# A change to a kernel

A Trainium2 kernel in raw Bass. Each change is traced through the code before it is run; then its result is given, and at the end why.

## The inputs

From the reference program:

~~~python
kernel_name = 'mk_adaln_attn_ffn_d1_seqx_r4_589c89'
~~~

The reference program's inputs, by name, type and shape:

~~~text
x: float32 [8, 512, 256]
fside_16xSxS_0: float32 [16, 512, 512]
cond_64: float32 [8, 64]
mask_BxS_bk0: bool [8, 512]
L0_cond_g_in: float32 [256]
L0_cond_null_attn_bias: float32 [16]
L0_cond_Wq: float32 [256, 1024]
L0_cond_Wkv: float32 [256, 128]
L0_cond_Wo: float32 [1024, 256]
L0_cond_g_out: float32 [256]
L0_attn_Wq: float32 [256, 256]
L0_attn_bq: float32 [256]
L0_attn_Wdown: float32 [256, 64]
L0_attn_bdown: float32 [64]
L0_attn_Wup: float32 [64, 512]
L0_attn_bup: float32 [512]
L0_attn_Wout: float32 [256, 256]
L0_attn_bout: float32 [256]
L0_cond2_wt: float32 [8, 256]
L0_cond2_wg: float32 [8, 64]
L0_cond2_w_gate: float32 [8, 256, 128]
L0_cond2_w_up: float32 [8, 256, 128]
L0_cond2_w_down: float32 [8, 128, 256]
L0_cond2_sw_gate: float32 [256, 256]
L0_cond2_sw_up: float32 [256, 256]
L0_cond2_sw_down: float32 [256, 256]
L0_ffn_in_proj_w: float32 [768, 256]
L0_ffn_in_proj_b: float32 [768]
L0_ffn_out_proj_w: float32 [256, 256]
L0_ffn_out_proj_b: float32 [256]
L0_ffn_ln1_g: float32 [256]
L0_ffn_ln1_b: float32 [256]
L0_ffn_ln2_g: float32 [256]
L0_ffn_ln2_b: float32 [256]
L0_ffn_w_group: float32 [256, 4]
L0_ffn_b_group: float32 [4]
L0_ffn_w_expert: float32 [4, 256, 2]
L0_ffn_b_expert: float32 [4, 2]
L0_ffn_w1: float32 [8, 256, 512]
L0_ffn_b1: float32 [8, 512]
L0_ffn_w2: float32 [8, 512, 256]
L0_ffn_b2: float32 [8, 256]
~~~

## The kernel

This version passes the check below. Parts that the changes do not touch are left out, as marked.

~~~python
from contextlib import ExitStack
import numpy as np
import concourse.bass as bass
from concourse import mybir
F32 = mybir.dt.float32
F32R = mybir.dt.float32r
I32 = mybir.dt.int32
U8 = mybir.dt.uint8
BF16 = mybir.dt.bfloat16
ALU = mybir.AluOpType
ACT = mybir.ActivationFunctionType
AX = mybir.AxisListType.X
P = 128
NB = 8
S = 512
NT = 4
D = 256
H = 16
DH = 64
NN = NB * NT
# ... lines 21 to 38 left out
class Counts:
# ... lines 40 to 53 left out
    def did(self, name, *key):
        step = 16 if name[:2] in ("d_", "i_") else 1
        if not self.real:
            if name not in self.sem:
                self.begin(name)
            assert name not in self.over, name
            i = self.sem[name][0]
            self.count[i] += step
            assert key not in self.value[name], (name, key)
            self.value[name][key] = self.count[i]
        return self.sem[name][1], step
    def mark(self):
        self.landed.append([(name, *list(v)[-1]) for name, v in self.value.items() if name[:2] in ("d_", "i_")])
    def retire(self, last, kept=()):
        for name in list(self.sem):
            if name not in self.over and self.born[name] <= last and not name.startswith(kept):
                self.over.add(name)
                self.idle[name[:2] == "i_"].append(self.sem[name])
# ... lines 72 to 74 left out
    def wait_ge(self, *conds):
        if not self.c.real:
            return
        want = {}
        flat = list(conds)
        while flat:
            x = flat.pop(0)
            if isinstance(x, list):
                flat = x + flat
            elif x is not None:
                i, sem = self.c.sem[x[0]]
                v = self.c.value[x[0]][x[1:]]
                if v > max(self.seen.get(i, 0), want.get(i, (0, 0))[0]):
                    want[i] = (v, sem)
        for i, (v, sem) in want.items():
            self.e.wait_ge(sem, v)
            self.seen[i] = v
class Cell:
    def __init__(self, ap, *over):
        self.ap, self.over = ap, list(over)
class Use:
    def __init__(self, i, cell):
        self.i, self.ap, self.room = i, cell.ap, cell.over
class Ring:
    def __init__(self, cells):
        self.cells = [c if isinstance(c, Cell) else Cell(c) for c in cells]
        self.n, self.taken = 0, {}
    def take(self, key, *over):
        if key not in self.taken:
            i = self.n % len(self.cells)
            self.n += 1
            self.taken[key] = Use(i, self.cells[i])
            self.cells[i].over = list(over)
        return self.taken[key]
    def of(self, key):
        return self.taken[key] if key in self.taken else Use(0, self.cells[0])
# ... lines 111 to 115 left out
        at = (self.pos + 31) // 32 * 32
        self.pos = at + size
        assert self.pos <= self.end, (name, self.pos, self.end)
        return self.nc.alloc_sbuf_tensor_at(name, list(shape), dt, offset=at)
# ... lines 120 to 128 left out
def at(name, *key):
    return (name, *key)
def merge(*streams):
    done, out = [0] * len(streams), []
# ... lines 133 to 138 left out
    for g, _ in streams:
# ... lines 140 to 142 left out
def weave(*streams):
    done = [0] * len(streams)
# ... lines 145 to 202 left out
def order_one():
# ... lines 204 to 207 left out
    def step(m):
        new, old, done = m < last, 1 <= m <= last, 2 <= m <= last + 1
# ... lines 210 to 250 left out
    sb, top = Arena(nc, k.base, k.split), Arena(nc, k.split, k.hi)
# ... lines 252 to 300 left out
    k.ob.cells[0].over = [at("nvwo_mm", 0)]
# ... lines 302 to 308 left out
        if step in ("hs", "hv"):
# ... lines 310 to 317 left out
def ln_tiles(sb, tag, n):
    return [dict(st=sb(f"{tag}st{i}", [P, NT, 6]), mv=sb(f"{tag}mv{i}", [P, NT, 2]),
                 ve=sb(f"{tag}ve{i}", [P, NT]), rs=sb(f"{tag}rs{i}", [P, NT])) for i in range(n)]
def sync_one(k, sp, w):
    ins, did = k.ins, k.c.did
# ... lines 323 to 325 left out
    def once(name, dst, src):
        sp.dma_start(dst, src).then_inc(*did("d_" + name, 0))
    once("ident", cols(k.ident), ins["c_ident"])
    sp.dma_start(cols(k.xin), xv[0]).then_inc(*did("d_xin", 0))
    once("gin", cols(k.gin), ins["g_in"])
    once("wq", cols(k.wq), ins["cond_wq"].rearrange("(c p) n -> p c n", p=P))
    for j in range(2):
        sp.dma_start(k.wk[:, :, j, :], wkv[:, :, 0:DH]).then_inc(*did("d_wk", j))
# ... lines 334 to 336 left out
    for j in range(2):
        sp.dma_start(k.nv[DH * j:DH * j + DH, :], nvc).then_inc(*did("d_nv", j))
# ... lines 339 to 344 left out
    sp.dma_start(k.wup[0:DH, :], ins["attn_wup"]).then_inc(*did("d_wup", 0))
    sp.dma_start(k.wup[DH:DH + 1, :], ins["attn_bup"].rearrange("(o n) -> o n", o=1)).then_inc(*did("d_wup", 1))
# ... lines 347 to 349 left out
def sync_one_steps(k, sp, w, order):
    ins, did = k.ins, k.c.did
    xv = ins["x"].rearrange("b (t p) d -> b p t d", p=P)
    for step, *key in order:
        if step == "keys":
            b = key[0]
            if b + 1 < NB:
                w.wait_ge(at("turn_x", b, 0), at("turn_x", b, 1))
                sp.dma_start(cols(k.xin), xv[b + 1]).then_inc(*did("d_xin", b + 1))
            m8 = k.mrow.of(b)
            w.wait_ge(m8.room)
            sp.dma_start(m8.ap[:, :], ins["mask"][b:b + 1, :].bitcast(U8).broadcast_to([P, S])).then_inc(*did(f"d_mrow{b % 2}", b))
        elif step == "turn_o":
# ... lines 363 to 365 left out
            sp.dma_start(x.ap[:, :], ins["x"][b, t * P:(t + 1) * P, :]).then_inc(*did(f"d_xr{t % 2}", b, t))
        elif step == "x1":
            b, t = key
            w.wait_ge(at("x1", b, t))
            sp.dma_start(k.x1d[b * NT + t], x1_tile(k, b, t)).then_inc(*did(f"d_x1_{t % 2}", b, t))
def tensor_one(k, pe, w, order):
    did, ident = k.c.did, k.ident
    for step, *key in order:
# ... lines 374 to 516 left out
        elif step == "x1":
            b, t = key
            m = k.rM.take(("x1", b, t), at("x1", b, t))
            ot = k.oT.of((b, t))
# ... lines 521 to 524 left out
def vector_one(k, dv, w, order):
    did = k.c.did
    rM, rS = k.rM, k.rS
    for step, *key in order:
# ... lines 529 to 553 left out
        elif step == "keys":
# ... lines 555 to 557 left out
            dv.tensor_scalar(mn.ap[:, :], m8.ap[:, :], 1.0, -NEG, ALU.subtract, ALU.mult).then_inc(*did("maskm", b))
        elif step == "vals":
# ... lines 560 to 565 left out
            dv.scalar_tensor_tensor(sn.ap[:, :, :], m.ap[:, 256:256 + NT * H], -1.0, k.nb[:, :, :], ALU.mult, ALU.subtract).then_inc(*did("snl", b))
# ... lines 567 to 604 left out
        elif step == "norm_o":
# ... lines 606 to 610 left out
            for j in range(2):
                dv.tensor_scalar(k.hn[:, 2 * u + j, :], k.acc[u][:, j * D:(j + 1) * D], n["mv"][:, j, 0:1], n["rs"][:, j:j + 1],
                                 ALU.subtract, ALU.mult).then_inc(*did("norm_o", b, 2 * u + j))
# ... lines 614 to 618 left out
        elif step in ("hs", "hv"):
# ... lines 620 to 624 left out
        elif step == "hs_soft":
# ... lines 626 to 632 left out
            dv.tensor_tensor(s3, s3, sm.ap[:, 0, :].unsqueeze(2).broadcast_to([P, H, H]), ALU.subtract).then_inc(*did("hs_d", b, t))
# ... lines 634 to 651 left out
def ln_stats(k, dv, w, tag, key, n, srcs):
    did = k.c.did
    for i, s in enumerate(srcs):
        dv.bn_stats(n["st"][:, i, :], s).then_inc(*did(tag + "_st", *key, i))
    for i in range(len(srcs)):
        w.wait_ge(at(tag + "_st", *key, i))
        dv.bn_aggr(n["mv"][:, i, :], n["st"][:, i, :]).then_inc(*did(tag + "_ag", *key, i))
    w.wait_ge(at(tag + "_ag", *key, len(srcs) - 1))
    dv.tensor_scalar(n["ve"][:, 0:len(srcs)], n["mv"][:, 0:len(srcs), 1], EPS, None, ALU.add).then_inc(*did(tag + "_ve", *key))
# ... lines 661 to 695 left out
def scalar_one(k, ac, w, order):
    did = k.c.did
    rM, rS = k.rM, k.rS
    for step, *key in order:
# ... lines 700 to 704 left out
        elif step == "norm_x":
            b, n = key[0], k.lnx[0]
            w.wait_ge(at("lnx_nm", b))
            for t in range(NT):
                ac.activation(k.xin[:, t, :], k.xin[:, t, :], ACT.Identity, bias=k.nmr[:, t:t + 1],
                              scale=n["rs"][:, t:t + 1]).then_inc(*did("norm_x", b, t))
# ... lines 711 to 716 left out
        elif step == "keys":
# ... lines 718 to 720 left out
            ac.activation(kz.ap[:, :], rM.of(("keys", b)).ap, ACT.Copy).then_inc(*did("kcp", b))
        elif step == "queries":
# ... lines 723 to 725 left out
            ac.activation(q.ap[:, :], rM.of(("queries", b, p)).ap, ACT.Copy, scale=0.125).then_inc(*did("qcp", b, p))
        elif step == "spread":
# ... lines 728 to 730 left out
            ac.activation(r.ap[:, :, :].rearrange("p t (j d) -> p t j d", j=2),
                          k.rcb.of(b).ap[:, 2 * p:2 * p + 2, :].rearrange("p j t -> p t j").unsqueeze(3).broadcast_to([P, NT, 2, DH]),
                          ACT.Copy).then_inc(*did("rcw", b, p))
        elif step == "values":
# ... lines 735 to 737 left out
            ac.activation(r.ap[:, :], rS.of(("R", b, p)).ap, ACT.Copy).then_inc(*did("rsb", b, p))
        elif step == "nulls":
# ... lines 740 to 742 left out
            ac.activation(nulls(pb.ap), of_pair(sn.ap, p), ACT.Copy).then_inc(*did("nulls", b, p))
        elif step == "soft":
# ... lines 745 to 752 left out
            if t == NT - 1:
                pn = k.pnn.take(b, at("pnT_t", b))
                w.wait_ge(at("exp", b, p, NT - 1, 1), pn.room)
                ac.activation(pn.ap[:, 2 * p:2 * p + 2, :].rearrange("p j (a b) -> p j a b", a=2), nulls(pb.ap), ACT.Copy).then_inc(*did("pnn", b, p))
        elif step == "turn_p":
# ... lines 758 to 761 left out
            i = ac.activation(pt.ap[:, KEYCOL[kt]:KEYCOL[kt] + n], m.ap[:, 0:n], ACT.Copy)
            if lot == 1:
                i = ac.activation(pt.ap[:, KEYCOL[3]:KEYCOL[4]], m.ap[:, n:n + P], ACT.Copy)
# ... lines 765 to 777 left out
        elif step == "kv2":
# ... lines 779 to 782 left out
            ac.activation(heads(kv.ap[:, 0, :]), m4[:, :, 0, :], ACT.Copy).then_inc(*did("kv2c", b, t, 0))
            ac.activation(kv.ap[:, 1, :].rearrange("p (d g) -> p g d", g=H), m4[:, :, 1, :], ACT.Copy).then_inc(*did("kv2c", b, t, 1))
# ... lines 785 to 789 left out
        elif step == "turn_o":
            b, t = key
            ot = k.oT.take((b, t), at("wout", b, t))
            w.wait_ge(at("oT_t", b, t), ot.room)
            ac.activation(ot.ap[:, :, :], rM.of(("turn_o", b, t)).ap[:, 0:D].rearrange("p (c k) -> p c k", c=2),
                          ACT.Copy).then_inc(*did("oT", b, t))
def gpsimd_one(k, po, w, order):
    did = k.c.did
    for step, *key in order:
# ... lines 799 to 805 left out
        elif step == "ln_x":
            n = k.lnx[0]
            w.wait_ge(at("lnx_ve", *key), at("mhalf", 0))
            po.tensor_tensor(n["rs"][:, 0:NT], n["ve"][:, 0:NT], k.mhalf[:, 0:NT], ALU.pow).then_inc(*did("lnx_rs", *key))
            w.wait_ge(at("minus", 0))
            po.tensor_tensor(k.nmr[:, :], n["mv"][:, :, 0], k.minus[:, :], ALU.mult).then_inc(*did("lnx_ne", *key))
            w.wait_ge(at("lnx_rs", *key), at("lnx_ne", *key))
            po.tensor_tensor(k.nmr[:, :], k.nmr[:, :], n["rs"][:, 0:NT], ALU.mult).then_inc(*did("lnx_nm", *key))
        elif step == "null":
            n = k.lno[key[1]]
            w.wait_ge(at("lno_ve", *key), at("mhalf", 0))
            po.tensor_tensor(n["rs"][:, 0:2], n["ve"][:, 0:2], k.mhalf[:, 0:2], ALU.pow).then_inc(*did("lno_rs", *key))
        elif step == "clear" and key[0] == 0:
            po.memset(k.zt[:, :], 0.0).then_inc(*did("zero", 0))
        elif step in ("hs", "hv"):
# ... lines 821 to 835 left out
def order_early():
# ... lines 837 to 840 left out
    for n in range(*LOT[0]):
        out.append(("scatter", n))
        if n % 2:
            out.append(("shared", n // 2))
    return out
def order_tail(heads_left):
    early, out, due = order_early(), [("e_weights",)], -6.0
    for x in heads_left:
        out.append(x)
        due += 1.0
        while early and due >= 1.0:
            due -= 1.0
            out.append(early.pop(0))
    return out + early + [("e_load",)]
def order_two():
# ... lines 856 to 858 left out
    for x in routes(1):
        out.append(x)
        if i < 2 * NB + 2 and x[0] in ("r_soft", "r_rank", "r_cnt", "count"):
            out.append(("shared", i))
# ... lines 863 to 866 left out
def setup_two(k, nc, ins):
    sb, low = Arena(nc, k.split, k.hi), Arena(nc, k.base + 17 * 1024, k.split)
# ... lines 869 to 876 left out
    k.before = sb("ew_before", [P, E8, E8])
# ... lines 878 to 894 left out
    k.cum = [[sb(f"e_cum{g}{i}", [P, 2 * (n1 - n0), E8]) for i in range(3)] for g, (n0, n1) in enumerate(LOT)]
# ... lines 896 to 898 left out
    k.more = sb("e_more", [P, E8, 2 * NN])
# ... lines 900 to 911 left out
    k.bank = [Cell(k.ps[:, i, :]) for i in range(8)]
# ... lines 913 to 923 left out
    k.mg1 = at_("mw_g1", [P, D])
    k.mb1 = at_("mw_b1", [P, D])
# ... lines 926 to 929 left out
def sync_two(k, sp, w, order):
    did = k.c.did
    for step, *key in order:
        if step == "shared":
            i = key[0]
            if i >= 3 and i % 2 == 1:
                b = (i - 3) // 2
                w.wait_ge(at("sh_y", b, 1))
                sp.dma_start(k.yd[b * NT:(b + 1) * NT].rearrange("t p d -> p t d"), cols(k.yb.of(b).ap)).then_inc(*did(f"d_yd{b % 2}", b))
        elif step == "expert":
            j = key[0]
            if 0 <= j - 3 < NS_E // 2:
                y = k.eys.of(j - 3)
                w.wait_ge(at("e_yc", j - 3))
                sp.dma_start(k.yed[pairs_of(j - 3), :].rearrange("(u p) d -> p u d", p=P), y.ap[:, :, :]).then_inc(*did(f"d_eys{(j - 3) % 3}", j - 3))
def tensor_two(k, pe, w, order):
    did, ident = k.c.did, k.ident
    for step, *key in order:
# ... lines 948 to 951 left out
        elif step == "r_last":
            k.rR.cells, k.rR.n = [k.bank[0], k.bank[4]], 0
            k.rD.cells, k.rD.n = [k.bank[7], k.bank[0]], 0
# ... lines 955 to 1012 left out
        elif step == "mha_load":
            k.rD.cells, k.rD.n = [k.bank[7], k.bank[2]], 0
# ... lines 1015 to 1055 left out
    did = k.c.did
# ... lines 1057 to 1064 left out
        elif step in ("r_soft", "r_rank", "r_cnt", "r_oh"):
# ... lines 1066 to 1119 left out
def count(k, dv, w, g):
    did = k.c.did
# ... lines 1122 to 1136 left out
    dv.tensor_tensor(exc[:, :, :], inc[:, :, :], mt, ALU.subtract).then_inc(*did("c_exc", g, 0))
# ... lines 1138 to 1156 left out
def slots(k, dv, w):
    did = k.c.did
# ... lines 1159 to 1163 left out
    dv.tensor_tensor(k.more[:, :, :], tot.unsqueeze(2).broadcast_to([P, E8, n]),
                     k.thr[:, 0:n].unsqueeze(1).broadcast_to([P, E8, n]), ALU.is_gt).then_inc(*did("s_tot", 1))
    w.wait_ge(at("s_tot", 1))
    dv.tensor_reduce(nt, k.more[:, :, :], AX, ALU.add).then_inc(*did("s_tot", 2))
    w.wait_ge(at("s_tot", 2))
    dv.tensor_tensor(k.more[:, :, 0:E8], k.before[:, :, :], wide8(nt, E8), ALU.mult).then_inc(*did("s_tot", 3))
    w.wait_ge(at("s_tot", 3))
    dv.tensor_reduce(first, k.more[:, :, 0:E8], AX, ALU.add).then_inc(*did("s_first", 0))
# ... lines 1172 to 1180 left out
    dv.tensor_scalar(te, te, 1.0, None, ALU.subtract).then_inc(*did("s_te", 1))
# ... lines 1182 to 1184 left out
    dv.tensor_tensor(at_, k.iota[:, 0:NS_E], own, ALU.subtract).then_inc(*did("s_own", 1))
# ... lines 1186 to 1193 left out
    did = k.c.did
# ... lines 1195 to 1205 left out
def route(k, dv, w, step, g):
    did = k.c.did
# ... lines 1208 to 1213 left out
    if step == "r_soft":
# ... lines 1215 to 1217 left out
        dv.tensor_tensor(lv, lv, wide(0), ALU.subtract).then_inc(*did("r_s", g, 1))
# ... lines 1219 to 1244 left out
def scalar_two(k, ac, w, order):
    did, ins = k.c.did, k.ins
    def load(name, i, dst, src):
        ac.dma_start(dst, src).then_inc(*did("d_" + name, i))
    for step, *key in order:
# ... lines 1250 to 1270 left out
        elif step == "r_init":
            w.wait_ge(at("e_cs", 0))
            ac.activation(k.cs[:, :], k.rR.of(("cs",)).ap[0:E8, 0:NB], ACT.Copy, scale=0.5).then_inc(*did("e_csc", 0))
        elif step == "r_turn":
            b = key[0]
            for c in range(2):
                w.wait_ge(at("e_tr", b, c))
                ac.activation(k.exT[:, b, c, :], k.rR.of(("turn", b, c)).ap, ACT.Copy).then_inc(*did("e_xT", b, c))
# ... lines 1279 to 1288 left out
        elif step == "shared":
            i = key[0]
            if i < 2 * NB:
                l = k.lk.take(i, at("sh_ml", i))
                w.wait_ge(at("sh_mm", i), l.room)
                ac.activation(l.ap[:, 0, :], k.rG.of(("sh", i)).ap, ACT.Copy, scale=0.01).then_inc(*did("sh_lk", i))
            if i >= 3 and i % 2 == 1:
                b = (i - 3) // 2
                y = k.yb.take(b, at(f"d_yd{b % 2}", b))
                for v in range(2):
                    w.wait_ge(at("sh_d", b, v), y.room)
                    ac.activation(y.ap[:, 2 * v:2 * v + 2, :], k.rD.of(("sh", b, v)).ap.rearrange("p (t d) -> p t d", t=2),
                                  ACT.Copy).then_inc(*did("sh_y", b, v))
        elif step == "mha_load":
# ... lines 1303 to 1308 left out
            load("mw", 5, cols(k.mg1), row(ins["ln1_g"]))
            load("mw", 6, cols(k.mb1), row(ins["ln1_b"]))
            w.wait_ge(at("d_yd0", 0))
            load("m_x0", 0, cols(k.mx), k.yd[0:NT].rearrange("t p d -> p t d"))
        elif step == "expert":
            j = key[0]
            if j < NS_E // 2:
                t = k.esT.take(j, at("e_gu", j))
                w.wait_ge(at("e_sT_t", j), t.room)
                ac.activation(t.ap[:, :, :, :], k.rR.of(("e", j)).ap.rearrange("p (u c k) -> p u c k", u=2, c=2), ACT.Copy).then_inc(*did("e_sT", j))
            if 0 <= j - 1 < NS_E // 2:
# ... lines 1320 to 1323 left out
                ac.activation(q.ap[:, 0, :, :], m4[:, :, 0, :], ACT.Copy, scale=0.01).then_inc(*did("e_lk", n))
            if 0 <= j - 2 < NS_E // 2:
# ... lines 1326 to 1328 left out
                ac.activation(a.ap[:, :, :], k.rU.of(("e", n)).ap[:, 0:2 * P].rearrange("p (u k) -> p u k", u=2), ACT.Copy).then_inc(*did("e_aS", n))
def gpsimd_two(k, po, w, order):
    did = k.c.did
# ... lines 1332 to 1351 left out
G4 = 4
SLOTS = 8 * G4
def fetch_steps(b):
    return {4: [("p_x", b)], 6: [("p_gather", b, 0)], 8: [("p_gather", b, 1)], 11: [("p_blend", b, 0)],
            12: [("p_gather", b, 2)], 14: [("p_blend", b, 1)], 15: [("p_gather", b, 3)], 18: [("p_blend", b, 2)],
            22: [("p_blend", b, 3)], 23: [("p_keep", b)]}
TURN, QK, VAL, FT, FO = (0, 1), (4, 6, 8, 12), (14, 16), (13, 15, 21, 23), (20, 22, 28, 30)
def period(b):
    out = [[] for _ in range(SLOTS)]
    more = {}
    if b + 2 < NB:
# ... lines 1363 to 1373 stand in the diff
        if 0 <= b < NB:
            out[s].append(("m_st", b, g, t, 1 - half))
        if b + 1 < NB:
            out[s].append(("m_max", b + 1, g, t, half))
        n = 32 * b + s
        v = n - 3
        if v >= 0 and v % 2 == 0 and v // 32 < NB:
            out[s].append(("m_av", v // 32, v % 32 // 8, v % 8 // 2))
            if v % 8 == 6:
                out[s].append(("m_of", v // 32, v % 32 // 8))
        if s % 8 == 3 and 0 <= n - 11 < 32 * NB:
            out[s].append(("m_back", (n - 11) // 32, (n - 11) % 32 // 8))
        if s % 8 == 2 and 0 <= n + 24 < 32 * NB:
            out[s].append(("m_neg", (n + 24) // 32, (n + 24) % 32 // 8))
        out[s] += fetch.get(s, []) + more.get(s, [])
    if b == NB - 3:
        load = [x for e in range(E8) for x in (("g_w1", e), ("g_w2", e))] + [("g_b1",)]
        for i, x in enumerate(load):
            out[i + 4].append(x)
    if b == NB - 2:
        out[30].append(("h_tables",))
    if b == NB - 1:
        out[3].append(("h_load",))
        for i in range(HLOT[0][1] // NT):
            for j, x in enumerate(("h_turn", "h_score", "h_back")):
# ... lines 1399 to 1409 stand in the diff
    out += [("p_qk", 0, g) for g in range(G4)] + [("p_v", 0, 0), ("p_v", 0, 1)] + first(1)
    for b in range(-1, NB + 1):
        out += period(b)
    out += [(x, NB - 1) for x in ("h_turn", "h_score", "h_back")] + [("h_gate", 1), ("h_count", 1)]
    return out + [("h_scatter", n) for n in range(*HLOT[1])] + [("h_slots",)]
def setup_three(k, nc, ins):
    sb = Arena(nc, k.end2, k.hi)
    k.order3 = order_three()
    k.w1, k.w2 = sb("hw_w1", [P, E8, 2 * F]), sb("hw_w2", [P, E8, 4 * D])
    k.b1 = sb("hw_b1", [P, E8 * F])
    k.mbq = sb("m_bq", [P, G4])
# ... lines 1421 to 1427 left out
    for i in range(12):
        k.k2.cells[i].over = [at("m_k0", i)]
    at_v = sb.pos
    k.va = Ring([sb(f"m_va{i}", [P, NT, H, 32]) for i in range(3)])
    for i in range(3):
        k.va.cells[i].over = [at("m_va1", i)]
    k.mmx = Ring([sb(f"m_mx{i}", [P, NT, P]) for i in range(3)])
    for i in range(3):
        k.mmx.cells[i].over = [at("m_mx0", i)]
    at_p = sb.pos
    k.pt = Ring([sb(f"m_pt{i}", [P, G4, S]) for i in range(2)])
# ... lines 1439 to 1450 stand in the diff
    k.early = dict(y=area(at_y, four), v2=area(at_v + 2 * four, four), mx=area(at_v + 3 * four, 3 * NT * P * 4),
# ... lines 1452 to 1457 stand in the diff
    did, ins = k.c.did, k.ins
    for step, *key in order:
        if step == "p_x":
            b = key[0]
            if b:
                w.wait_ge(at("m_tr", b - 1, 1), at("d_myd", b - 1), at(f"d_yd{b % 2}", b))
                sp.dma_start(cols(k.mx), k.yd[b * NT:(b + 1) * NT].rearrange("t p d -> p t d")).then_inc(*did("d_mx", b))
        elif step == "p_qk":
            b, g = key
            q, u = k.q2.of((b, g)), k.k2.take((b, g), at("m_ST", b, g, NT - 1, 1), at("m_ST", b, g, NT - 1, 0))
            w.wait_ge(at("m_qkc", b, g), u.room)
            for j in range(4):
                sp.dma_start(u.ap[32 * j:32 * j + 16, :], q.ap[32 * j + 16:32 * j + 32, :]).then_inc(*did(f"d_k{u.i}", b, g, j))
        elif step == "p_keep":
# ... lines 1472 to 1486 stand in the diff
        elif step == "g_w2":
            x = key[0]
            sp.dma_start(k.w2[:, x, :].rearrange("p (c d) -> p c d", c=4), ins["w2"][x].rearrange("(c p) d -> p c d", p=P)).then_inc(*did("d_hw", x, 1))
        elif step == "g_b1":
            sp.dma_start(k.b1[:, :], row(ins["b1"].rearrange("x f -> (x f)"))).then_inc(*did("d_hw", E8, 0))
def tensor_three(k, pe, w, order):
    did, ident = k.c.did, k.ident
    for step, *key in order:
        if step == "p_turn":
            b, c = key
            m = k.qM.take(("turn", b, c), at("m_yT", b, c))
# ... lines 1498 to 1501 left out
        elif step == "p_qk":
            b, g = key
            m = k.qM.take(("qk", b, g), at("m_qkc", b, g))
# ... lines 1505 to 1508 left out
        elif step == "p_v":
            b, u = key
            m = k.qM.take(("v", b, u), at("m_vc", b, u))
# ... lines 1512 to 1527 left out
        elif step == "m_neg":
            b, g = key
            m, x = k.qM.take(("neg", b, g), at("m_less", b, g)), k.mmx.of((b, g))
# ... lines 1531 to 1534 left out
        elif step == "m_st":
            b, g, kt, half = key
            m, q, kk = k.qE.take((b, g, kt, half), at("m_exp", b, g, kt, half)), k.q2.of((b, g)), k.k2.of((b, g))
# ... lines 1538 to 1543 left out
        elif step == "m_av":
            b, g, kt = key
            v, p = k.va.of(b), k.pt.of((b, g, kt))
            if kt == 0:
                k.qO.take((b, g), at("m_of", b, g))
            m = k.qO.of((b, g))
            w.wait_ge([at("m_exp", b, g, kt, j) for j in range(2)], at("m_vc", b, 1), m.room if kt == 0 else None)
            for j in range(4):
                i = pe.matmul(m.ap[32 * j:32 * j + 32, :], v.ap[:, kt, 4 * g + j, :], p.ap[:, j, :],
                              start=(kt == 0), stop=(kt == NT - 1), tile_position=(0, 32 * j))
            i.then_inc(*did("m_AV", b, g, kt))
        elif step == "m_back":
            b, g = key
            m = k.qM.take(("back", b, g), at("m_on", b, g))
            w.wait_ge(at("m_of", b, g), m.room)
            for t in range(NT):
                i = pe.transpose(m.ap[:, t * P:(t + 1) * P], k.of[:, t * P:(t + 1) * P], ident[:, :])
# ... lines 1561 to 1578 stand in the diff
        if step == "m_init":
            w.wait_ge(at("d_mw", 6))
            dv.tensor_scalar(k.mbq[:, :], k.mbqk[:, 0:G4], k.mbqk[:, G4:G4 + 1], None, ALU.mult).then_inc(*did("m_bq", 0))
            for i in range(3):
                dv.memset(k.va.cells[i].ap[:, :, :, :], 1.0).then_inc(*did("m_va1", i))
                dv.memset(k.mmx.cells[i].ap[:, :, :], 0.0).then_inc(*did("m_mx0", i))
        elif step == "p_blend":
            b, t = key
# ... lines 1587 to 1592 left out
        elif step == "p_v":
            b, u = key
            m, v = k.qM.of(("v", b, u)), k.va.take(b, at("m_AV", b, 3, NT - 1))
# ... lines 1596 to 1605 left out
        elif step == "m_neg":
# ... lines 1607 to 1609 left out
            dv.tensor_tensor(q[:, :], q[:, :], k.qM.of(("neg", b, g)).ap, ALU.subtract).then_inc(*did("m_less", b, g))
        elif step == "m_back":
            b, g = key
            m4 = k.qM.of(("back", b, g)).ap.rearrange("p (t h d) -> p t h d", t=NT, h=G4)
            ot = k.ots.take(b, at("m_oTt", b, NT - 1))
            w.wait_ge(at("m_ofT", b, g))
            if (b, g) != (0, 0):
                w.wait_ge(at("m_on", *((b, g - 1) if g else (b - 1, 3))))
            dv.reciprocal(k.rc[:, :, :], m4[:, :, :, 16]).then_inc(*did("m_rc", b, g))
            w.wait_ge(at("m_rc", b, g), ot.room)
            dv.tensor_tensor(ot.ap[:, :, 4 * g:4 * g + 4, :], m4[:, :, :, 0:16],
# ... lines 1621 to 1636 stand in the diff
    did, ins = k.c.did, k.ins
    for step, *key in order:
        if step == "m_init":
            w.wait_ge(at("d_mw", 6))
            for i in range(12):
                ac.activation(k.k2.cells[i].ap[:, :], k.mbqk[:, G4 + 1:G4 + 2].broadcast_to([P, S]), ACT.Copy).then_inc(*did("m_k0", i))
        elif step == "p_turn":
            b, c = key
# ... lines 1645 to 1647 left out
            ac.activation(k.yT[:, c, :], k.qM.of(("turn", b, c)).ap, ACT.Copy).then_inc(*did("m_yT", b, c))
        elif step == "p_qk":
# ... lines 1650 to 1652 left out
            ac.activation(u.ap[:, :], k.qM.of(("qk", b, g)).ap, ACT.Identity, bias=k.mbq[:, g:g + 1],
                          scale=k.mbqk[:, G4:G4 + 1]).then_inc(*did("m_qkc", b, g))
        elif step == "m_of":
# ... lines 1656 to 1658 left out
                w.wait_ge(at("m_ofT", *((b, g - 1) if g else (b - 1, 3))))
            ac.activation(k.of[:, :], k.qO.of((b, g)).ap, ACT.Copy).then_inc(*did("m_of", b, g))
        elif step == "m_st":
            b, g, kt, half = key
            p = k.pt.take((b, g, kt), at("m_AV", b, g, kt))
            w.wait_ge(at("m_ST", b, g, kt, half), p.room)
            ac.activation(p.ap[:, 2 * half:2 * half + 2, :], k.qE.of((b, g, kt, half)).ap, ACT.Exp).then_inc(*did("m_exp", b, g, kt, half))
        elif step == "f_turn":
# ... lines 1667 to 1673 stand in the diff
        if step == "p_gather":
            b, t = key
            if (b, t) == (0, 0):
                w.wait_ge([at(f"d_eys{n % 3}", n) for n in range(NS_E // 2 - 3, NS_E // 2)])
            for u in range(2):
                y = k.myg.take((b, t, u), at("m_ga", b, t, u))
# ... lines 1680 to 1698 stand in the diff
            if b >= NB - 2:
                w.wait_ge([at("m_ST", NB - 3, G4 - 1, NT - 1, i) for i in range(2)])
            out = z.ap[:, :] if b < NB - 2 else k.x2b[b][:, t, :]
            po.tensor_tensor(out, z.ap[:, :], k.mb1[:, :], ALU.add).then_inc(*did("m_lb", b, t))
HLOT = ((0, NN - 2 * NT), (NN - 2 * NT, NN))
def hlot(b):
    return b // (NB - 2)
def order_four():
# ... lines 1707 to 1709 left out
    for b in range(NB):
# ... lines 1711 to 1713 left out
        out.append(("h_norm", b))
    return out
def setup_four(k, nc, ins):
    k.order4 = order_four()
    k.ysd = nc.dram_tensor("ys_scratch", [NS_H * P, D], F32).ap()
    two = [[a(f"h_x2_{2 * i + j}", [P, NT, D]) for j in range(2)] for i, a in enumerate(k.x2a)]
    k.x2b = [x for x2 in two for x in x2]
    e, sb = k.early, Spaces(*k.spare)
# ... lines 1722 to 1727 left out
    k.hcum = [[e["v0"](f"h_cum{g}{i}", [P, n1 - n0, E8]) for i in range(3)] for g, (n0, n1) in enumerate(HLOT)]
# ... lines 1729 to 1756 left out
    bank = [Cell(k.ps[:, i, :], at("m_max", NB - 1, G4 - 1, NT - 1, 1) if i < 4 else None) for i in range(8)]
# ... lines 1758 to 1763 left out
def sync_four(k, sp, w, order):
    did, ins = k.c.did, k.ins
    def load(name, i, dst, src):
        sp.dma_start(dst, src).then_inc(*did("d_" + name, i))
    for step, *key in order:
# ... lines 1769 to 1780 left out
        elif step == "h_load":
            w.wait_ge([at("m_ST", NB - 2, G4 - 1, NT - 1, i) for i in range(2)])
            for b in range(NB - 2):
                w.wait_ge([at(f"d_x2_{t}", b, t) for t in range(NT)])
                load(f"hx2{b}", 0, cols(k.x2b[b]), k.x2d[b * NT:(b + 1) * NT].rearrange("t p d -> p t d"))
# ... lines 1786 to 1791 left out
        elif step == "h_expert":
            j = key[0]
            if 0 <= j - 3 < NS_H:
                n = j - 3
                w.wait_ge(at("h_yb", n))
                sp.dma_start(k.ysd[n * P:(n + 1) * P, :], k.hys.of(n).ap[:, :]).then_inc(*did(f"d_hys{n % 3}", n))
        elif step == "h_norm":
            b = key[0]
            w.wait_ge(at("h_res", b, NT - 1))
            sp.dma_start(k.out[b].rearrange("(t p) d -> p t d", p=P), k.hxr[:, b * NT:(b + 1) * NT, :]).then_inc(*did("d_out", b))
            if b == NB - 1:
                w.wait_ge(at("d_out", b))
def tensor_four(k, pe, w, order):
    did, ident = k.c.did, k.ident
    for step, *key in order:
        if step == "h_turn":
# ... lines 1808 to 1814 stand in the diff
        elif step == "h_score":
            b = key[0]
            m, xt = k.hS.take(("score", b), at("h_lgT", b)), k.hxT.of(b)
            w.wait_ge(at("h_xT", b, 1), at("d_gx", 8), at("d_bg", 0), at("d_bx", 0), m.room)
            for c in range(2):
                i = pe.matmul(m.ap[0:12, :], k.wgx[:, c, :], xt.ap[:, c, :], start=(c == 0), stop=(c == 1))
            i.then_inc(*did("h_lg", b))
        elif step == "h_back":
            b = key[0]
            l = k.hlgT.of(b)
            g = hlot(b)
            if b * NT == HLOT[g][0]:
# ... lines 1827 to 1829 left out
            for t in range(NT):
                n = b * NT + t - HLOT[g][0]
                i = pe.transpose(m.ap[:, n * 12:(n + 1) * 12], l.ap[:, t * P:(t + 1) * P], ident[0:12, 0:12])
            i.then_inc(*did("h_lgb", b))
        elif step == "h_count":
            g = key[0]
            n0, n1 = HLOT[g]
# ... lines 1837 to 1878 left out
        elif step == "h_sum":
# ... lines 1880 to 1882 left out
            pe.matmul(m.ap[:, 0:D], ident[:, :], k.x2b[n // NT][:, n % NT, :], start=True, stop=False)
            w.wait_ge(at(f"i_hyg{n % 8}", n), at("h_dg", n))
            pe.matmul(m.ap[:, 0:D], g.ap[:, :], y.ap[:, :], start=False, stop=True).then_inc(*did("h_z", n))
def vector_four(k, dv, w, order):
    did = k.c.did
    for step, *key in order:
# ... lines 1889 to 1915 left out
        elif step == "h_norm":
# ... lines 1917 to 1923 left out
            for i, z in enumerate(ns):
                dv.scalar_tensor_tensor(k.x2b[b][:, i, :], k.hZ.of(z).ap[:, 0:D], n["mv"][:, i, 0:1], k.g2[:, :],
                                        ALU.subtract, ALU.mult).then_inc(*did("h_cen", z))
            w.wait_ge(at("lnh_rs", b), at("h_xrb", NN - 1))
            for i, z in enumerate(ns):
                w.wait_ge(at("h_cen", z))
                dv.scalar_tensor_tensor(k.hxr[:, z, :], k.x2b[b][:, i, :], n["rs"][:, i:i + 1], k.hxr[:, z, :],
                                        ALU.mult, ALU.add).then_inc(*did("h_res", b, i))
def hcount(k, dv, w, g):
    did = k.c.did
    n0, n1 = HLOT[g]
# ... lines 1935 to 1952 left out
    dv.tensor_tensor(exc[:, :, :], inc[:, :, :], mt, ALU.subtract).then_inc(*did("hc_exc", g, 0))
# ... lines 1954 to 1971 left out
def hslots(k, dv, w):
    did = k.c.did
    tot, nt, first, base = [k.htot[:, i, :] for i in range(1, 5)]
    n = HLOT[1][1] - HLOT[1][0]
# ... lines 1976 to 1995 left out
    dv.tensor_scalar(te, te, 1.0, None, ALU.subtract).then_inc(*did("hs_te", 1))
# ... lines 1997 to 1999 left out
    dv.tensor_tensor(at_, k.hiota[:, :], own, ALU.subtract).then_inc(*did("hs_own", 1))
# ... lines 2001 to 2007 left out
def hplaces(k, dv, w, g):
    did = k.c.did
    n0, n1 = HLOT[g]
# ... lines 2011 to 2019 left out
def gating(k, dv, w, g):
    did = k.c.did
    n0, n1 = HLOT[g]
# ... lines 2023 to 2029 left out
    w.wait_ge(at("m_AV", NB - 2, G4 - 1, NT - 1), at("m_mT", NB - 1, G4 - 1))
    w.wait_ge(at("h_lgb", HLOT[g][1] // NT - 1))
# ... lines 2032 to 2036 left out
    dv.tensor_tensor(gl, gl, wide(0), ALU.subtract)
    dv.tensor_tensor(xl, xl, qwide(1), ALU.subtract).then_inc(*did("hg_sub", g))
# ... lines 2039 to 2072 left out
    dv.tensor_tensor(pairs[:, :, :, 1], quad(7), pairs[:, :, :, 0], ALU.subtract).then_inc(*did("hg_out", g))
def scalar_four(k, ac, w, order):
    did, ins = k.c.did, k.ins
    for step, *key in order:
        if step == "h_turn":
# ... lines 2078 to 2080 left out
            for c in range(2):
                w.wait_ge(at("h_tr", b, c), xt.room)
                ac.activation(xt.ap[:, c, :], k.hA.of(("turn", b, c)).ap, ACT.Copy).then_inc(*did("h_xT", b, c))
        elif step == "h_score":
            b = key[0]
            l = k.hlgT.take(b, at("h_lgb", b))
            w.wait_ge(at("h_lg", b), at("m_mT", NB - 1, G4 - 1), l.room)
            ac.activation(l.ap[:, :], k.hS.of(("score", b)).ap[0:12, :], ACT.Identity, bias=k.bgx[:, 0:1]).then_inc(*did("h_lgT", b))
        elif step == "h_gate":
            g = key[0]
            l = k.hlg[:, HLOT[g][0]:HLOT[g][1], :]
            w.wait_ge(at("hg_sub", g))
            ac.activation(l, l, ACT.Exp).then_inc(*did("hg_exp", g))
        elif step == "h_expert":
            j = key[0]
            if j < NS_H:
                t = k.hsT.take(j, at("h_h", j))
                w.wait_ge(at("h_sT_t", j), t.room)
                ac.activation(t.ap[:, :, :], k.hA.of(("e", j)).ap[:, 0:D].rearrange("p (c k) -> p c k", c=2), ACT.Copy).then_inc(*did("h_sT", j))
# ... lines 2100 to 2104 left out
        elif step == "h_collect":
# ... lines 2106 to 2108 left out
            ac.activation(g.ap[:, :], k.ident[:, :], ACT.Copy, scale=k.gsum[:, n:n + 1]).then_inc(*did("h_dg", n))
def gpsimd_four(k, po, w, order):
    did = k.c.did
    for step, *key in order:
        if step == "h_scatter":
            n = key[0]
            w.wait_ge(at("hc_pos", n // HLOT[0][1]))
            po.indirect_dma_start(k.xed, bass.IndirectOffsetOnAxis(ap=k.hsposi[:, n:n + 1], axis=0), k.x2b[n // NT][:, n % NT, :],
# ... lines 2117 to 2133 left out
        elif step == "h_norm":
# ... lines 2135 to 2137 left out
            po.tensor_tensor(n["rs"][:, 0:NT], n["ve"][:, 0:NT], k.mhalf[:, 0:NT], ALU.pow).then_inc(*did("lnh_rs", b))
ONE = frozenset("turn_h lat q2 kv2 hs hs_soft hs_sum hv hv_end turn_o x1".split())
class Kernel:
    def __init__(self, nc, ctx, ins, out):
# ... lines 2142 to 2144 left out
        self.ps = ctx.enter_context(nc.psum_tensor("ps", [P, 8, 512], F32))
        self.x1d = nc.dram_tensor("x1_scratch", [NN, P, D], F32).ap()
        self.x2d = nc.dram_tensor("x2_scratch", [NN, P, D], F32).ap()
        self.xed = nc.dram_tensor("xe_scratch", [E8 * CAP, D], F32).ap()
        self.lo, self.hi = nc.sbuf_base, nc.sbuf_usable_end
        sb = Arena(nc, self.lo, self.hi)
# ... lines 2151 to 2162 left out
def sync_program(k, sp, w, part):
    if part == 0:
        sync_one(k, sp, w)
    elif part == 1:
        for x in k.tail:
            (sync_one_steps if x[0] in ONE else sync_two)(k, sp, w, [x])
    elif part == 2:
        sync_two(k, sp, w, k.order2)
    elif part == 3:
        for x in k.order3:
            (sync_four if x[0][:2] == "h_" else sync_three)(k, sp, w, [x])
    else:
        sync_four(k, sp, w, k.order4)
# ... lines 2176 to 2269 left out
    before = np.tril(np.ones((8, 8), np.float32), -1)
# ... lines 2271 to 2282 left out
def layout(inputs):
# ... lines 2284 to 2308 left out
    t.update(constants())
# ... lines 2310 to 2321 left out
~~~

## The check

Each version is built for the chip and then run in the instruction-level simulator with its race detector on. The run must end, and the outputs must be finite and agree with the reference within bounds. A version can fail by a data race, a semaphore race, a deadlock, NaN or inf, wrong values, a read of memory that it has not written, or a refusal by the build. The simulator fills memory that was never written with NaN and refuses most reads of bytes that still belong to an earlier tile.

## Change 1, to the kernel above

~~~diff
--- before.py
+++ after.py
@@ -1363,11 +1363,16 @@
         more.update({TURN[c]: [("p_turn", b + 2, c)] for c in range(2)})
         more.update({QK[g]: [("p_qk", b + 2, g)] for g in range(G4)})
         more.update({VAL[u]: [("p_v", b + 2, u)] for u in range(2)})
-    if 1 <= b <= NB:
-        more.update({FT[t]: [("f_turn", b - 1, t)] for t in range(NT)})
+    if 1 <= b < NB:
+        more.update({FT[t]: [("f_load", b - 1, t), ("f_bias", b - 1, t), ("f_turn", b - 1, t)] for t in range(NT)})
         more.update({FO[t]: [("f_out", b - 1, t)] for t in range(NT)})
         for t in range(NT):
             more.setdefault(FO[t] + 1, []).append(("f_norm", b - 1, t))
+    if b == NB - 1:
+        for t in range(NT):
+            more[FO[t] + 1].append(("f_load", b, t))
+        more.setdefault(24, []).append(("f_bias", b, 0))
+        more.setdefault(26, []).append(("f_bias", b, 1))
     fetch = fetch_steps(b + 3) if b + 3 < NB else {}
     for s in range(SLOTS):
         g, t, half = s // 8, s % 8 // 2, s % 2
@@ -1399,11 +1404,19 @@
                 out[6 + 3 * i + j].append((x, i))
         out[25].append(("h_gate", 0))
         out[27].append(("h_count", 0))
-        out[29] += [("h_scatter", n) for n in range(*HLOT[0])]
     if b == NB:
-        for j, x in enumerate(("h_turn", "h_score", "h_back")):
-            out[10 + j].append((x, NB - 2))
+        del out[4:]
+        out[2].append(("h_turn", NB - 2))
+        out.append(last_rows(iter([("h_scatter", n) for n in range(*HLOT[0])])))
     return [x for part in out for x in part]
+def last_rows(lots):
+    b = NB - 1
+    some = lambda n: [next(lots) for _ in range(n)]
+    out = [("f_turn", b, t) for t in range(NT)] + [("f_bias", b, 2)] + some(3) + [("f_bias", b, 3)] + some(6)
+    out += [("h_score", b - 1), ("f_out", b, 0)] + some(1)
+    out += [("f_out", b, 1), ("f_norm", b, 0), ("h_back", b - 1)] + some(1)
+    out += [("f_out", b, 2), ("f_norm", b, 1)] + some(1) + [("f_out", b, 3), ("f_norm", b, 2), ("f_norm", b, 3)]
+    return out + list(lots)
 def order_three():
     first = lambda b: [x for part in fetch_steps(b).values() for x in part]
     out = [("m_init",)] + first(0) + [("p_turn", 0, 0), ("p_turn", 0, 1)]
@@ -1439,12 +1452,14 @@
     k.of = sb("m_of", [P, S])
     k.rc = sb("m_rc", [P, NT, G4])
     k.ots = Ring([sb(f"m_ot{i}", [P, NT, H, 16]) for i in range(2)])
-    k.moT = Ring([sb(f"m_oT{i}", [P, 2, P]) for i in range(2)])
-    k.zb = Ring([sb(f"m_z{i}", [P, D]) for i in range(4)])
+    k.moT = Ring([sb(f"m_oT{i}", [P, 2, P]) for i in range(3)])
+    k.zb = [Ring([sb(f"m_z{t}", [P, D])]) for t in range(NT)]
     k.lnm = ln_tiles(sb, "m_ln", 1)
     end = (sb.pos + 31) // 32 * 32
     k.qM, k.qS = Ring([k.ps[:, 6, :]]), Ring([k.ps[:, 0:2, :], k.ps[:, 2:4, :]])
     k.qE, k.qO = Ring([k.ps[:, 4:6, :]]), Ring([k.ps[:, 7, :]])
+    done = [at("m_exp", NB - 1, G4 - 1, NT - 1, j) for j in range(2)]
+    k.qF = Ring([Cell(k.ps[:, 4, :], done), Cell(k.ps[:, 5, :], done), Cell(k.ps[:, 7, :], at("m_of", NB - 1, G4 - 1)), k.qM.cells[0]])
     four = 4 * S * 4
     area = lambda at, n: Arena(nc, at, at + n)
     k.x2a = [area(at_q + 2 * four, four), area(at_k, four), area(at_q, four), area(at_k + 2 * four, four)]
@@ -1452,6 +1467,9 @@
                    v0=area(at_v, four), end=Arena(nc, end, k.hi))
     k.spare = [area(at_q + four, four), area(at_k + four, four), area(at_v + four, four), Arena(nc, at_p, end),
                Arena(nc, k.base, k.end2), k.early["end"]]
+def tile_norm(k, t):
+    n = k.lnm[0]
+    return dict(st=n["st"][:, t:t + 1, :], mv=n["mv"][:, t:t + 1, :], ve=n["ve"][:, t:t + 1], rs=n["rs"][:, t:t + 1])
 def band(ap, j):
     return ap[32 * j:32 * j + 32]
 def sync_three(k, sp, w, order):
@@ -1472,15 +1490,15 @@
             b = key[0]
             w.wait_ge(at("m_ga", b, NT - 1, 1))
             sp.dma_start(k.yd[b * NT:(b + 1) * NT].rearrange("t p d -> p t d"), cols(k.mx)).then_inc(*did("d_myd", b))
-        elif step == "f_turn":
-            b, t = key
-            z = k.zb.of((b, t))
+        elif step == "f_load":
+            b, t = key
+            z = k.zb[t].of((b, t))
             w.wait_ge(z.room, at("d_myd", b))
             sp.dma_start(z.ap[:, :], k.yd[b * NT + t]).then_inc(*did(f"d_mz{t}", b, t))
         elif step == "f_norm" and key[0] < NB - 2:
             b, t = key
             w.wait_ge(at("m_lb", b, t))
-            sp.dma_start(k.x2d[b * NT + t], k.zb.of((b, t)).ap[:, :]).then_inc(*did(f"d_x2_{t}", b, t))
+            sp.dma_start(k.x2d[b * NT + t], k.zb[t].of((b, t)).ap[:, :]).then_inc(*did(f"d_x2_{t}", b, t))
         elif step == "g_w1":
             x = key[0]
             sp.dma_start(k.w1[:, x, :].rearrange("p (c f) -> p c f", c=2), ins["w1"][x].rearrange("(c p) f -> p c f", p=P)).then_inc(*did("d_hw", x, 0))
@@ -1561,18 +1579,20 @@
             i.then_inc(*did("m_ofT", b, g))
         elif step == "f_turn":
             b, t = key
-            m, ot = k.qM.take(("fT", b, t), at("m_oT", b, t)), k.ots.of(b)
+            m, ot = rows_ring(k, b).take(("fT", b, t), at("m_oT", b, t)), k.ots.of(b)
             w.wait_ge(at("m_on", b, 3), m.room)
             for c in range(2):
                 i = pe.transpose(m.ap[:, c * P:(c + 1) * P], ot.ap[:, t, 8 * c:8 * c + 8, :], ident[:, :])
             i.then_inc(*did("m_oTt", b, t))
         elif step == "f_out":
             b, t = key
-            m, q = k.qM.take(("fo", b, t), at("m_zs", b, t)), k.moT.of((b, t))
+            m, q = rows_ring(k, b).take(("fo", b, t), at("m_zs", b, t)), k.moT.of((b, t))
             w.wait_ge(at("m_oT", b, t), m.room)
             for c in range(2):
                 i = pe.matmul(m.ap[:, 0:D], q.ap[:, c, :], k.mwo[:, c, :], start=(c == 0), stop=(c == 1))
             i.then_inc(*did("m_wo", b, t))
+def rows_ring(k, b):
+    return k.qM if b < NB - 1 else k.qF
 def vector_three(k, dv, w, order):
     did = k.c.did
     for step, *key in order:
@@ -1621,16 +1641,21 @@
                              k.rc[:, :, :].unsqueeze(3).broadcast_to([P, NT, G4, 16]), ALU.mult).then_inc(*did("m_on", b, g))
         elif step == "f_out":
             b, t = key
-            z, n = k.zb.of((b, t)), k.lnm[0]
+            z, n = k.zb[t].of((b, t)), tile_norm(k, t)
             w.wait_ge(at("m_wo", b, t), at("m_zb", b, t))
-            dv.tensor_tensor(z.ap[:, :], k.qM.of(("fo", b, t)).ap[:, 0:D], z.ap[:, :], ALU.add).then_inc(*did("m_zs", b, t))
+            dv.tensor_tensor(z.ap[:, :], rows_ring(k, b).of(("fo", b, t)).ap[:, 0:D], z.ap[:, :], ALU.add).then_inc(*did("m_zs", b, t))
             w.wait_ge(at("m_zs", b, t))
-            if (b, t) != (0, 0):
-                w.wait_ge(at("m_xn", *((b, t - 1) if t else (b - 1, NT - 1))))
+            if b:
+                w.wait_ge(at("m_xn", b - 1, t))
             ln_stats(k, dv, w, "lnm", key, n, [z.ap[:, :]])
         elif step == "f_norm":
             b, t = key
-            z, n = k.zb.of((b, t)), k.lnm[0]
+            z, n = k.zb[t].of((b, t)), tile_norm(k, t)
+            if b == NB - 1:
+                dv.scalar_tensor_tensor(z.ap[:, :], z.ap[:, :], n["mv"][:, 0, 0:1], k.mg1[:, :], ALU.subtract, ALU.mult).then_inc(*did("m_xn", b, t))
+                w.wait_ge(at("lnm_rs", b, t), at("m_xn", b, t))
+                dv.scalar_tensor_tensor(k.x2b[b][:, t, :], z.ap[:, :], n["rs"][:, 0:1], k.mb1[:, :], ALU.mult, ALU.add).then_inc(*did("m_lv", b, t))
+                continue
             w.wait_ge(at("lnm_rs", b, t))
             dv.tensor_scalar(z.ap[:, :], z.ap[:, :], n["mv"][:, 0, 0:1], n["rs"][:, 0:1], ALU.subtract, ALU.mult).then_inc(*did("m_xn", b, t))
 def scalar_three(k, ac, w, order):
@@ -1667,7 +1692,7 @@
             b, t = key
             q = k.moT.take((b, t), at("m_wo", b, t))
             w.wait_ge(at("m_oTt", b, t), q.room)
-            ac.activation(q.ap[:, :, :], k.qM.of(("fT", b, t)).ap[:, 0:D].rearrange("p (c k) -> p c k", c=2), ACT.Copy).then_inc(*did("m_oT", b, t))
+            ac.activation(q.ap[:, :, :], rows_ring(k, b).of(("fT", b, t)).ap[:, 0:D].rearrange("p (c k) -> p c k", c=2), ACT.Copy).then_inc(*did("m_oT", b, t))
 def gpsimd_three(k, po, w, order):
     did = k.c.did
     for step, *key in order:
@@ -1680,19 +1705,22 @@
                 n = u * NN + b * NT + t
                 w.wait_ge(y.room)
                 po.indirect_dma_start(y.ap[:, :], None, k.yed, bass.IndirectOffsetOnAxis(ap=k.epos[:, n:n + 1], axis=0)).then_inc(*did(f"i_mg{y.i}", b, t, u))
-        elif step == "f_turn":
-            b, t = key
-            z = k.zb.take((b, t), at(f"d_x2_{t}", b, t) if b < NB - 2 else at("m_lb", b, t))
+        elif step == "f_load":
+            b, t = key
+            k.zb[t].take((b, t), at(f"d_x2_{t}", b, t) if b < NB - 2 else at("m_lb", b, t) if b < NB - 1 else None)
+        elif step == "f_bias":
+            b, t = key
+            z = k.zb[t].of((b, t))
             w.wait_ge(at(f"d_mz{t}", b, t))
             po.tensor_tensor(z.ap[:, :], z.ap[:, :], k.mbo[:, :], ALU.add).then_inc(*did("m_zb", b, t))
         elif step == "f_out":
             b, t = key
-            z, n = k.zb.of((b, t)), k.lnm[0]
+            n = tile_norm(k, t)
             w.wait_ge(at("lnm_ve", b, t))
             po.tensor_tensor(n["rs"][:, 0:1], n["ve"][:, 0:1], k.mhalf[:, 0:1], ALU.pow).then_inc(*did("lnm_rs", b, t))
-        elif step == "f_norm":
-            b, t = key
-            z = k.zb.of((b, t))
+        elif step == "f_norm" and key[0] < NB - 1:
+            b, t = key
+            z = k.zb[t].of((b, t))
             w.wait_ge(at("m_xn", b, t))
             po.tensor_tensor(z.ap[:, :], z.ap[:, :], k.mg1[:, :], ALU.mult).then_inc(*did("m_lg", b, t))
             w.wait_ge(at("m_lg", b, t))
@@ -1808,7 +1836,7 @@
             b = key[0]
             for c in range(2):
                 m = k.hA.take(("turn", b, c), at("h_xT", b, c))
-                w.wait_ge(at(f"d_hx2{b}", 0) if b < NB - 2 else at("m_lb", b, NT - 1), m.room)
+                w.wait_ge(at(f"d_hx2{b}", 0) if b < NB - 2 else at("m_lb" if b < NB - 1 else "m_lv", b, NT - 1), m.room)
                 for t in range(NT):
                     i = pe.transpose(m.ap[:, t * P:(t + 1) * P], k.x2b[b][:, t, c * P:(c + 1) * P], ident[:, :])
                 i.then_inc(*did("h_tr", b, c))
~~~

### Trace

**Step 1. Hunks.**
- `period`: rows 0..6 get `f_load`, `f_bias`, `f_turn` at FT. Period 7 adds `f_load(7,t)` at FO+1 and `f_bias(7,0)`, `f_bias(7,1)` at 24 and 26.
- Period 8: cut to slots 0..3, `h_turn(6)` in slot 2, then `last_rows`, which also carries the lot 0 scatters.
- `setup_three`: `moT` 2 to 3 cells, `zb` as four one-cell rings, new `qF` over banks 4, 5, 7, 6. `tile_norm` slices `lnm` by t.
- `sync_three`: load moved to `f_load`; `zb[t]` names.
- `tensor_three`, `scalar_three`: `rows_ring` picks `qM` or `qF`.
- `vector_three`: per-tile statistics; batch 7 normalises on Vector, with `rs` still from gpsimd, and increments `m_lv`.
- `gpsimd_three`: take in `f_load`, add in `f_bias`, `f_norm` only below batch 7.
- `tensor_four`: `h_turn(7)` waits on `m_lv`.

**Step 2. Truncated period 8.** Does `del out[4:]` drop attention work? With b=8, n=256+s and v=n-3 stays below 256 only for s<3. Slot 1 gives v=254: `m_av(7,3,3)` and `m_of(7,3)`. Slot 3 gives n-11=248: `m_back(7,3)`. `m_st`, `m_max`, `m_neg` are all out of range. Only the old `f_*` and `h_*` steps stood in later slots; `last_rows` holds four each of turn, out and norm for row 7, biases 2 and 3, and `h_score(6)`, `h_back(6)`. The iterator has 24 scatters: 3+6+1+1+1=12 are drawn, `list(lots)` gives the other 12. Nothing is lost.

**Step 3. `zb` slots.** First trip: `zb[0]` has no room condition, and `f_load(0,0)` waits only `d_myd(0)`. Middle trip, b=3: room is `d_x2_0(2,0)`, the store out of the same bytes; it was issued in period 3 after `m_lb(2,0)`, and the load comes in period 4, slot 13. Last trip: `take((6,t), ... at("m_lb", b, t))` makes the room of (7,t) `m_lb(6,t)`, the gpsimd read of z. The sync load of (7,0) stands at slot 21, after `f_norm(6,0)` in the same list. `d_myd(7)` comes from `p_keep(7)` in period 4. The final over is `None`, which `wait_ge` skips. The bias add waits `d_mz{t}`, the full DMA increment.

**Step 4. Statistics columns.** Could (b,t) overwrite columns still read? `ln_stats` with one source touches st t, mv t, ve t. Before it, Vector waits `m_xn(b-1,t)`, whose instruction reads mv and rs and itself waited `lnm_rs(b-1,t)`, the reader of ve. Different t now have different bytes, so dropping the wait on the preceding tile removes nothing needed. Shapes are [P,1,6], [P,1,2], [P,1], matching the indices 0 used inside.

**Step 5. `moT`, a possible cycle.** Four `f_turn` steps precede the first `f_out`, with three cells. Scalar's `f_turn(7,3)` needs the cell of (7,0), released by `m_wo(7,0)`. Tensor reaches that after `f_turn(7,3)` and `h_score(6)`. Tensor `f_turn(7,3)` waits `m_on(7,3)` only. Tensor `h_score(6)` waits `h_xT(6,1)`, made by Scalar in slot 2, and an earlier release of `hS`. `f_out(7,0)` waits `m_oT(7,0)`. None of these needs Scalar's fourth turn. `h_back(6)` needs Scalar `h_score(6)`, which follows once `m_wo(7,0)` fires. The chain ends. In the ordinary period the order is fT0, fT1, fo0, fT2, fo1, fT3, which three cells hold easily.

**Step 6. PSUM.** `qF` takes: fT0 bank 4, fT1 bank 5, fT2 bank 7, fT3 bank 6, then fo0..fo3 on the same banks. Banks 4 and 5 wait both halves of `m_exp(7,3,3,j)`, a nested list that `wait_ge` flattens; `m_st` runs half 1 before half 0, and both are covered. Bank 7 waits `m_of(7,3)`. Bank 6 shares the `qM` Cell object, whose over is then `m_on(7,3)` from `back`. Each fo waits `m_oT` of its tile, the Scalar read. Every cross-engine pair on a bank thus has a wait, as the Trainium skill's PSUM page asks for bank by bank.

**Step 7. Banks 4, 5, 7 afterwards.** In phase four these cells have over `None`. Could Tensor write bank 4 while Vector reads fo0? Every tensor step after `last_rows` starts with `h_turn(7)`, which waits `m_lv(7,3)`; all four `m_zs` were waited on by Vector before it. Inside `last_rows` only `hS` and the ring of `h_back` are used. Their assignment and lines 1827 to 1829 are left out; lot 0 of the same steps runs during attention.

**Step 8. Vector's final norm.** First op reads z (after `m_zs`), mv (after `lnm_ag`), and mg1, ordered by `m_init`'s `d_mw` 6 wait. It writes z in place, after `lnm_st` was waited. The second waits `lnm_rs` and `m_xn`: the same-engine read-after-write has its semaphore. The operands are fp32 SBUF tensors with [P,1] pointer scalars, legal for Vector. The algebra, (z-mean)·g·rs+b, equals the old chain.

**Step 9. Missing `m_ST(NB-3)` wait.** `x2b[7]` lies in the upper half of at_k+2·8192, k2 cells 10 and 11. Index 4b+g mod 12 gives cells 8..11 to batch 5; batch 6 uses 0..3, batch 7 uses 4..7. So the last readers are the batch 5 score matmuls. Gpsimd waited `m_ST(5,3,3,i)` in `f_norm(6,0)` before its later `lnm_rs(7,t)`, and Vector waits that. Ordered through gpsimd.

**Step 10. Readers of `x2b[7]`.** `h_turn(7)` waits the fourth increment of `m_lv`, reachable only when all four have landed. The lot 1 scatters wait `hc_pos(1)`, which descends from `h_lgb(7)`. Any wait on `m_lb(7, …)` in left-out lines cannot be seen. `h_turn(6)` in slot 2 waits `m_lb(6,3)`, issued in period 7, slot 31.

**Step 11. Gpsimd order in `last_rows`.** `f_bias(7,3)` needs the load at slot 31, which needs `m_lb(6,3)`, already behind. Nine scatters follow, needing `hc_pos(0)` from Vector's slot 27. Then `f_out(7,0)` waits `lnm_ve(7,0)`. Vector needs `m_zb(7,0..3)`, all earlier on gpsimd. No cycle.

**Step 12. Space.** `moT` grows by 1 KiB per partition; `zb` is unchanged. The total cannot be formed.

**Step 13. Weighing.** No fault was found. The riskiest new access is Vector's write of `x2b[7]` over k2 cells without its own `m_ST` wait, closed by `w.wait_ge(at("lnm_rs", b, t), at("m_xn", b, t))`. Next is reuse of banks 4, 5, 7, closed by `done`, `m_of(7,3)` and the `m_lv` wait. The residue is unseen bank assignments and the 1 KiB. The forecast is that the version passes.

Verdict before the run: it passes the check (chance of passing: 83 in 100).

### Result

The version passed the check. It also gave the right result on a Trainium2 chip.

## Why change 1 passed

A near version failed with a semaphore race:

~~~text
SemaphoreRace: Pool (I-27630) waits for semaphore $166 s65 >= 177, which can be met by SP (I-28770) (incremented it to 177) and also by SP (I-28774) (incremented it to 193): on hardware the wait may pass after either.
~~~

From that version to this one:

~~~diff
--- before.py
+++ after.py
@@ -1454,5 +1454,5 @@
     k.ots = Ring([sb(f"m_ot{i}", [P, NT, H, 16]) for i in range(2)])
     k.moT = Ring([sb(f"m_oT{i}", [P, 2, P]) for i in range(3)])
-    k.zb = Ring([sb(f"m_z{i}", [P, D]) for i in range(4)])
+    k.zb = [Ring([sb(f"m_z{t}", [P, D])]) for t in range(NT)]
     k.lnm = ln_tiles(sb, "m_ln", 1)
     end = (sb.pos + 31) // 32 * 32
@@ -1493,5 +1493,5 @@
         elif step == "f_load":
             b, t = key
-            z = k.zb.of((b, t))
+            z = k.zb[t].of((b, t))
             w.wait_ge(z.room, at("d_myd", b))
             sp.dma_start(z.ap[:, :], k.yd[b * NT + t]).then_inc(*did(f"d_mz{t}", b, t))
@@ -1499,5 +1499,5 @@
             b, t = key
             w.wait_ge(at("m_lb", b, t))
-            sp.dma_start(k.x2d[b * NT + t], k.zb.of((b, t)).ap[:, :]).then_inc(*did(f"d_x2_{t}", b, t))
+            sp.dma_start(k.x2d[b * NT + t], k.zb[t].of((b, t)).ap[:, :]).then_inc(*did(f"d_x2_{t}", b, t))
         elif step == "g_w1":
             x = key[0]
@@ -1642,5 +1642,5 @@
         elif step == "f_out":
             b, t = key
-            z, n = k.zb.of((b, t)), tile_norm(k, t)
+            z, n = k.zb[t].of((b, t)), tile_norm(k, t)
             w.wait_ge(at("m_wo", b, t), at("m_zb", b, t))
             dv.tensor_tensor(z.ap[:, :], rows_ring(k, b).of(("fo", b, t)).ap[:, 0:D], z.ap[:, :], ALU.add).then_inc(*did("m_zs", b, t))
@@ -1651,5 +1651,5 @@
         elif step == "f_norm":
             b, t = key
-            z, n = k.zb.of((b, t)), tile_norm(k, t)
+            z, n = k.zb[t].of((b, t)), tile_norm(k, t)
             if b == NB - 1:
                 dv.scalar_tensor_tensor(z.ap[:, :], z.ap[:, :], n["mv"][:, 0, 0:1], k.mg1[:, :], ALU.subtract, ALU.mult).then_inc(*did("m_xn", b, t))
@@ -1708,8 +1708,8 @@
         elif step == "f_load":
             b, t = key
-            k.zb.take((b, t), at(f"d_x2_{t}", b, t) if b < NB - 2 else at("m_lb", b, t) if b < NB - 1 else None)
+            k.zb[t].take((b, t), at(f"d_x2_{t}", b, t) if b < NB - 2 else at("m_lb", b, t) if b < NB - 1 else None)
         elif step == "f_bias":
             b, t = key
-            z = k.zb.of((b, t))
+            z = k.zb[t].of((b, t))
             w.wait_ge(at(f"d_mz{t}", b, t))
             po.tensor_tensor(z.ap[:, :], z.ap[:, :], k.mbo[:, :], ALU.add).then_inc(*did("m_zb", b, t))
@@ -1721,5 +1721,5 @@
         elif step == "f_norm" and key[0] < NB - 1:
             b, t = key
-            z = k.zb.of((b, t))
+            z = k.zb[t].of((b, t))
             w.wait_ge(at("m_xn", b, t))
             po.tensor_tensor(z.ap[:, :], z.ap[:, :], k.mg1[:, :], ALU.mult).then_inc(*did("m_lg", b, t))
~~~

The place closest to breaking is the early loading of batch 7's rows. In period 7, slot 21 takes (6,2) and then (7,0), and slot 23 takes (6,3) and then (7,1).

In the near version `k.zb` was one ring of four cells, given out in take order. (7,0) therefore got the cell of (5,3), (6,3) got that of (6,0), and (7,3) got that of (7,0), whose over is `None`. So the load of (7,0) waited for no Pool step of (6,0), although both loads increment `d_mz0`. The load of (7,3) was ordered all the same: it follows, on SP, the load of (7,2), which waits `m_lb(6,2)`, and Pool does that step after its wait on `d_mz3` for (6,3).

The message shows this: a Pool wait for 177 could also be met by an SP increment to 193, 16 more. By the take order, the pair left unordered is the `d_mz0` loads of (6,0) and (7,0).

With `k.zb = [Ring([sb(f"m_z{t}", [P, D])]) for t in range(NT)]`, load (7,t) waits `m_lb(6,t)`. Pool does that step after its own wait on `d_mz{t}` for (6,t). For earlier batches `d_x2_{t}` follows `m_lb` in the same way.

The deciding rule is in the message. The DMA page gives the chip's side: two DMAs in flight on one semaphore can fill each other's count. The near version is not run on a chip.

The trace in hindsight. The forecast was right. Step 3 decided it by naming `m_lb(6,t)` as the room of load (7,t). It used that room for the bytes only and never asked whether a wait on `d_mz{t}` could be met by the next load, the risk the near version shows.

Step 11 is false at "Nine scatters follow": three are drawn before `f_bias(7,3)`, and `some(6)` puts six after it and before `f_out(7,0)`. The conclusion stands.

Step 9 assumes the placing of the `k2` cells, whose allocation is left out. Steps 7 and 10 rest partly on left-out rings and waits. The pass settles in the check the doubts about unseen banks and the 1 KiB growth; the chip run gave the right result too.

To carry over. When loads of a later batch are moved in among those of the current one, replay the ring's take order and check that each load is ordered, by its room condition or otherwise, after the consumer's wait on the semaphore that both loads increment, or after the increments that this wait counts.
